# A change to a kernel

A Trainium2 kernel in raw Bass. Each change is traced through the code before it is run; then its result is given, and at the end why.

## The inputs

The reference program's inputs, by name, type and shape:

~~~text
L0_attn_x: float32 [1, 1024, 256]
L0_attn_wq: float32 [256, 256]
L0_attn_wk: float32 [256, 256]
L0_attn_wv: float32 [256, 256]
L0_attn_wo: float32 [256, 256]
L0_ffn_gate_weight: float32 [64, 256]
L0_ffn_w_gate: float32 [64, 256, 96]
L0_ffn_w_up: float32 [64, 256, 96]
L0_ffn_w_down: float32 [64, 96, 256]
~~~

## The kernel

This version passes the check below. Parts that the changes do not touch are left out, as marked.

~~~python
from contextlib import ExitStack
import concourse.bass as bass
from concourse import mybir
F32 = mybir.dt.float32
F32R = mybir.dt.float32r
BF16 = mybir.dt.bfloat16
I32 = mybir.dt.int32
U32 = mybir.dt.uint32
ALU = mybir.AluOpType
ACT = mybir.ActivationFunctionType
AX = mybir.AxisListType
P = 128
N = 1024
D = 256
NT = N // P
DC = D // P
H = 16
DK = D // H
HG = 4
G = H // HG
VW = 32
VC = 20
E = 64
K = 8
I = 96
W_ROW = DC * 2 * I
EXTRA = 32
EXTRA_BITS = 5
CAP = P + EXTRA
EG = 4
NG = E // EG
XR = 272
ID, SLOT_AT = D, D + K
XROWS = N * K + 2 * P
SPILL_UNITS = 2 * P
TURN = 21
SPILL_TURNS = 3
BIG = float(1 << 20)
SLOT_BASE = float(1 << 14)
GBUFS = 4
MASKED = -1.0e30
TAKEN = -3.0e38
EPS = 1e-5
LN_BATCHES = (0, 2, 5, NT)
BOUNDED = "the table is made of experts clamped to E - 1"
B_BANKS, PV_BANK, A_BANKS = (0, 1, 2), 3, (5, 6, 7)
RING, GU_BANKS, EXTRA_BANK = (0, 1, 2), (5, 3), 7
HALF = N // 2
CT = NT // 2
SLOTS = 3
STEPS = [(0, kt) for kt in reversed(range(CT))] + [(1, kt) for kt in reversed(range(NT))]
NS = len(STEPS)
MAXIMA_AT = ((-1, NS, 68), (0, CT, 176), (0, NS, 296), (1, NS, 464), (2, NS, 576))
SUMS_FROM = 16
OUT_START, LAST_OUT = 14, 36
NEG_LAG = 2
STAGE_DMAS = 5
BEFORE_EXPERTS = 2
def a_units(i):
    if i < CT:
        low, width = [], (i + 1) * P
    else:
        low, width = [((j,), 0, HALF, False) for j in range(HG)], (i + 1 - CT) * P
    heads = min(HG, HALF // width)
    return low + [(tuple(range(j, j + heads)), HALF if i >= CT else 0, width, True) for j in range(0, HG, heads)]
def queries(step):
    half, kt = STEPS[step]
    return max(kt * P, half * HALF), (half + 1) * HALF
def attention_order():
    stream = []
    for g in range(G):
        tiles = list(reversed(range(CT))) + list(reversed(range(CT, NT)))
        for n, i in enumerate(tiles):
            units = a_units(i)
            for u, (heads, _, width, _) in enumerate(units):
                stream.append((len(heads) * width // P, [("max", g, i, u)]))
                if u == min(NEG_LAG, len(units) - 1) and n == CT:
                    stream.append((0, [("neg", g, 0)]))
                if u == min(NEG_LAG, len(units) - 1) and n == 0 and g > 0:
                    stream.append((0, [("neg", g - 1, 1)]))
        if g == G - 1:
# ... lines 82 to 85 left out
    for g in range(-1, G + 1):
        for step in range(NS):
            for j in range(HG):
                here = at[(g, step, j)] = []
                if (step, j) == (7, HG - 1) and 0 <= g < G:
                    here += [("post", g, 0)]
                if (step, j) == (3, HG - 1) and g >= 1:
                    here += [("post", g - 1, 1)]
                if (g, step, j) == (1, 5, 3):
# ... lines 95 to 103 left out
                for (at_0, units_0), (at_1, units_1) in zip([((-1, 0), 0)] + marks, marks):
                    if at_0 < now <= at_1 or (at_0[1] == NS and (at_0[0] + 1, 0) < now <= at_1):
                        first = at_0[1] if at_0[0] == at_1[0] else 0
                        span = sum(weight[first:at_1[1]]) * HG
                        done = sum(weight[first:step]) * HG + weight[step] * (j + 1)
                        share = units_0 + (units_1 - units_0) * done // span
                        break
                while stream and (taken < share or stream[0][0] == 0):
                    work, units = stream.pop(0)
                    taken += work
                    here += units
    return at
def ring_order():
    order = [("x", 0, 0), ("x", 0, 1)]
    for n in range(NG):
        for p in range(2):
            order += [("x", n + 1, p)] if n + 1 < NG else []
            order += [("y", n, p)]
    return order
def build(nc, x, cos, sin, w_in, w_out, w_gu, w_down, out):
    ctx = ExitStack()
    with ctx:
        def sb(name, shape, dt=F32):
            return ctx.enter_context(nc.sbuf_tensor(name, shape, dt))
        def sem(name):
            return ctx.enter_context(nc.semaphore(name))
        def dram(name, shape, dt=F32):
            return nc.dram_tensor(name, shape, dt).ap()
        WIN = 3 * D + E
        LUMP = 2 * P
# ... lines 134 to 142 left out
        ident_b = sb("ident_b", [P, P], BF16)
        ones_b = sb("ones_b", [P, P], BF16)
        zero_b = sb("zero_b", [P, P], BF16)
        before_b = sb("before_b", [P, P], BF16)
        base_b = sb("base_b", [P, P], BF16)
        mask_kq = sb("mask_kq", [P, P], BF16)
        fill_b = sb("fill_b", [P, 512], BF16)
        zero = sb("zero", [P, 512])
        part = sb("part", [P, 1])
# ... lines 152 to 155 left out
        minus_half = sb("minus_half", [P, NT])
        v_aug = sb("v_aug", [P, NT, H, VC])
        mx = sb("mx", [P, 2, 2, HG, CT])
        mx_low = sb("mx_low", [P, 2, HG, CT])
        neg_hi = sb("neg_hi", [HG * CT, 2, 2, P], F32R)
        neg_lo = sb("neg_lo", [HG * CT, 2, 2, P], F32R)
        att_raw = sb("att_raw", [P, N])
        rec = sb("rec", [P, 4, HG])
        att = sb("att", [P, NT, D])
# ... lines 165 to 196 left out
        table_gi = sb("table_gi", [1, SPILL_UNITS, 3], I32)
        chosen_before = att_flat[:, 0:NT * E // 2].bitcast(BF16).rearrange("p (t e) -> p t e", e=E)
        attT_first = rows_sb[:, 0:N]
        attT = rows_sb[:, N:2 * N]
        front = ExitStack()
        def front_sb(name, shape, dt=F32):
            return front.enter_context(nc.sbuf_tensor(name, shape, dt))
# ... lines 204 to 210 left out
        front.close()
        probs = sb("probs", [P, 2, HG, HALF])
        g_second = sb("gate_up_second", [P, EG * W_ROW])
        d_second = sb("down_second", [P, EG * D])
# ... lines 215 to 226 left out
        slot1 = [second.enter_context(nc.sbuf_tensor(name, [P, 2, HG, HALF], F32R)) for name in ("qz1", "kz1")]
# ... lines 228 to 236 left out
        def hidden_part(n):
            return work[0:I, h_at + n * h_size:h_at + (n + 1) * h_size].rearrange("p (e n) -> p e n", e=2)
# ... lines 239 to 244 left out
        part_hi = third.enter_context(nc.sbuf_tensor("part_hi", [P, 2, 4, LUMP], F32R))
        part_lo = third.enter_context(nc.sbuf_tensor("part_lo", [P, 2, 4, LUMP], F32R))
# ... lines 247 to 250 left out
        ps = ctx.enter_context(nc.psum_tensor("ps", [P, 8, 512], F32))
# ... lines 252 to 257 left out
        s_vchain = sem("vector_chain")
# ... lines 259 to 278 left out
        s_ap = sem("a_unit_made")
# ... lines 280 to 286 left out
        s_acc = sem("att_out")
# ... lines 288 to 346 left out
        CONSTS = 11
        SPILL_LOADS = 16 * 3 * EG
        CLEARS = (4, 4, 2)
# ... lines 350 to 358 left out
        def a_bank(unit):
            return ps[:, A_BANKS[a_no[unit] % len(A_BANKS)], :]
        def b_no(g, step, j):
            return (g * NS + step) * HG + j
        def head_rows(tile, g, j, tile_no, rows_):
            c, t = divmod(tile_no, CT)
            return tile[g % SLOTS][0:rows_, c, j, t * P:(t + 1) * P]
        def ring_bank(kind, n, p):
            return ps[:, RING[ring_no[(kind, n, p)] % len(RING)], :]
        def wait_ring(eng, kind, n, p):
            turn = ring_no[(kind, n, p)] - len(RING)
            if turn >= 0:
                was, m, q = ring[turn]
                eng.wait_ge(s_Xe[q], m + 1) if was == "x" else eng.wait_ge(s_ye, 2 * m + q + 1)
        def gate_up_banks(p):
            return ps[0:I, GU_BANKS[p]:GU_BANKS[p] + 2, :]
        def token_half(tile, c, row=64):
            return tile[row:P, c, :, :].rearrange("p h n -> p (h n)")
        def loop_groups(eng, more, body):
            with eng.Fori(1, SPILL_TURNS + 1) as turn:
                with eng.If(turn <= more):
                    with eng.Fori(0, TURN) as u:
                        body(turn * TURN + u + (1 - TURN))
        def load_more(eng):
            return eng.value_load(steps_i[0:1, 0:1], min_val=0, max_val=SPILL_TURNS)
# ... lines 384 to 394 left out
            def store_parts(m):
                for w, (tile, ready) in enumerate(((part_hi, s_hi), (part_lo, s_lo))):
                    sp.wait_ge(ready, 2 * m + 2)
                    sp.dma_start(qk_parts[:, w, :].rearrange("(b p) n -> p b n", p=P)[:, :, m * LUMP:(m + 1) * LUMP],
                                 tile[:, m % 2, :, :].bitcast(F32)).then_inc(s_parts[m % 2], 16)
# ... lines 400 to 412 left out
            def place_negmax(g, c):
                sp.wait_ge(s_neg, neg_order.index((g, c)) + 1)
                for r, src in ((96, neg_hi), (97, neg_lo)):
                    sp.dma_start(qz[g % SLOTS][r:r + 1, c, :, :].bitcast(F32).rearrange("o h (i q) -> o (h i) q", q=P),
                                 src[:, g % 2, c, :].bitcast(F32)).then_inc(s_negd[g % SLOTS][c], 16)
# ... lines 418 to 428 left out
            def load_gate_up(n):
                sp.dma_start(wgu[n % 2], w_gu[n].rearrange("p e w -> p (e w)")).then_inc(s_wg[n % 2], 16)
            def load_down(n):
                sp.dma_start(wdn[n % 2][0:I, :], w_down[n].rearrange("i e d -> i (e d)")).then_inc(s_wd[n % 2], 16)
            def registers(table, top):
                _, v = nc.values_load_multi_w_load_instructions(
                    table, engines=[mybir.EngineType.SP], min_val=0, max_val=top,
                    skip_runtime_bounds_check_because=BOUNDED)
                return v
            def load_rows(n):
                b = n % 2
                at = registers(first_i[0:1, n * EG:(n + 1) * EG], N * K)
                for e in range(EG):
                    sp.dma_start(xe[b][:, e, :], xd[bass.ds(at[e], P), :]).then_inc(s_xm[b], 16)
                for e in range(EG):
                    sp.dma_start(xe[b][e * EXTRA:(e + 1) * EXTRA, EG, :],
                                 xd[bass.ds(at[e] + P, EXTRA), :]).then_inc(s_xx[b], 16)
# ... lines 446 to 501 left out
            def spill_group(s):
                sp.wait_ge(s_ssc, s * 16)
                sp.dma_start(drop_now[:, :], drop_spill[:, bass.ds(s, 1), :].rearrange("p s a -> p (s a)")).then_inc(s_spill, 16)
                load_spill(s)
# ... lines 506 to 526 left out
        def _(pool):
            chained = [0]
            def link(ins):
                chained[0] += 1
                ins.then_inc(s_pchain, 1)
                pool.wait_ge(s_pchain, chained[0])
# ... lines 533 to 537 left out
            def spare_keys(b, w):
                pool.memset(token_half(kz[b], w, 0).bitcast(F32), 1.0).then_inc(s_clear[b], 1)
            spare_keys(0, 0)
            for n, (lo, hi) in enumerate(zip(LN_BATCHES, LN_BATCHES[1:])):
                pool.wait_ge(s_var, hi)
                pool.tensor_tensor(rstd[:, lo:hi], var_eps[:, lo:hi], minus_half[:, lo:hi], ALU.pow).then_inc(s_rstd, 1)
                if n == 0:
                    spare_keys(0, 1)
                    pool.memset(ones[:, :], 1.0).then_inc(s_ones, 1)
            def constants(n):
                if n == 0:
                    link(pool.memset(ident_b[:, :], 0.0))
                    pool.affine_select(out=ident_b[:, :], in_=ident_b[:, :], compare_op=ALU.not_equal, fill=1.0, base=0,
                                       pattern=[[-1, P]], channel_multiplier=1).then_inc(s_const, 1)
                    pool.memset(ones_b[:, :], 1.0).then_inc(s_const, 1)
                    pool.memset(zero_b[:, :], 0.0).then_inc(s_const, 1)
                if n == 0:
                    pool.memset(chosen_before[:, 0, :], 0.0).then_inc(s_before, 1)
                if n == 1:
                    link(pool.memset(base_b[:, :], 0.0))
                    pool.affine_select(out=base_b[:, :], in_=base_b[:, :], compare_op=ALU.not_equal, fill=SLOT_BASE, base=0,
                                       pattern=[[-1, P]], channel_multiplier=1).then_inc(s_const, 1)
                    link(pool.memset(before_b[:, :], 1.0))
                    pool.affine_select(out=before_b[:, :], in_=before_b[:, :], compare_op=ALU.is_gt, fill=0.0, base=0,
                                       pattern=[[1, P]], channel_multiplier=-1).then_inc(s_const, 1)
                if n == 2:
# ... lines 564 to 566 left out
                if n == 3:
                    pool.memset(fill_b[:, :], 0.0).then_inc(s_const, 1)
                if n == 4:
                    pool.iota(part[:, :], [[0, 1]], base=0, channel_multiplier=1,
                              allow_small_or_imprecise_dtypes=True).then_inc(s_const, 1)
                    pool.iota(part_i[:, 0:1], [[0, 1]], base=0, channel_multiplier=1).then_inc(s_const, 1)
                    pool.iota(unit_at[:, :], [[EXTRA, SPILL_UNITS]], base=0, channel_multiplier=0,
                              allow_small_or_imprecise_dtypes=True).then_inc(s_const, 1)
                if n == 6:
                    link(pool.memset(rows[:, :, D:XR], 0.0))
                    pool.iota(rows[:, :, ID], [[P * K, NT]], base=0, channel_multiplier=K,
                              allow_small_or_imprecise_dtypes=True).then_inc(s_pad, 1)
                if n == 5 and VC > DK + 1:
                    link(pool.memset(v_aug[:, :, :, DK + 1:VC], 0.0))
                if n == 5:
                    pool.memset(v_aug[:, :, :, DK:DK + 1], 1.0).then_inc(s_const, 1)
            def add_choices(t):
                pool.wait_ge(s_chosen, t)
                pool.wait_ge(s_before, t)
                pool.tensor_tensor(chosen_before[:, t, :], chosen_before[:, t - 1, :], chosen[:, t - 1, :],
                                   ALU.add).then_inc(s_before, 1)
            for t in range(NT):
# ... lines 589 to 607 left out
            def scatter(source, at, signal):
                pool.indirect_dma_start(yd[:, :], bass.IndirectOffsetOnAxis(ap=at, axis=0), source, None,
                                        bounds_check=N * K - 1, oob_is_err=False).then_inc(signal, 16)
            for n in range(NG):
                b = n % 2
# ... lines 613 to 619 left out
            def spill_group(s):
                pool.wait_ge(s_sye, s + 1)
                pool.sem_inc(s_sbeg, 1)
                scatter(yx_sb[0], dst[:, 0, EG:EG + 1], s_ssc)
# ... lines 624 to 628 left out
        def _(act):
            act.dma_start(cos_sb[:, :, :], cos).then_inc(s_rope_tab, 16)
            act.dma_start(sin_sb[:, :, :], sin).then_inc(s_rope_tab, 16)
            act.wait_ge(s_zero, 1)
            def zeros(lo, hi, n):
                return zero[lo:hi, :].rearrange("p (a n) -> p a n", a=1).to_broadcast([hi - lo, n, 512])
            act.dma_start(xd[N * K:XROWS, :].rearrange("(a p) d -> p a d", p=P),
                          zero[:, 0:XR].rearrange("p (a n) -> p a n", a=1).to_broadcast([P, 2, XR])).then_inc(s_filled, 16)
            def spare_queries(b, w):
                act.activation(token_half(qz[b], w).rearrange("p (a n) -> p a n", n=512), zeros(64, P, HG),
                               ACT.Copy).then_inc(s_clear[b], 1)
            spare_queries(0, 0)
            spare_queries(0, 1)
            def xT_out(t):
                act.wait_ge(s_xT, t + 1)
                act.activation(xnT[:, :, t * P:(t + 1) * P],
                               ps[:, t % 2, 0:DC * P].rearrange("p (c n) -> p c n", n=P), ACT.Copy).then_inc(s_xTe, 1)
            def v_out(t):
                act.wait_ge(s_projv, t + 1)
                bank = ps[:, 4 + t % 2, :]
                act.activation(logits[:, t, :], bank[:, D:D + E], ACT.Copy)
                act.activation(v_aug[:, t, :, 0:DK], bank[:, 0:D].rearrange("p (h c) -> p h c", c=DK),
                               ACT.Copy).then_inc(s_vlog, 1)
            def hi_out(t):
                m = t // 2
                act.wait_ge(s_qkT, t + 1)
                if m >= 2:
                    act.wait_ge(s_parts[m % 2], 32 * (m // 2))
                act.activation(part_hi[:, m % 2, :, t % 2 * P:(t % 2 + 1) * P],
                               ps[:, 6 + t % 2, :].rearrange("p (b n) -> p b n", n=P), ACT.Copy).then_inc(s_hi, 1)
            xT_out(0)
            for t in range(NT):
# ... lines 661 to 666 left out
            spare_queries(1, 0)
            spare_queries(1, 1)
            for b in range(2):
                act.wait_ge(s_parts[b], 64)
            for w in range(2):
                act.activation(token_half(qz[2], w).rearrange("p (a n) -> p a n", n=512), zeros(64, P, HG), ACT.Copy)
                act.activation(token_half(kz[2], w).rearrange("p (a n) -> p a n", n=512), zeros(64, P, HG),
                               ACT.Copy, bias=1.0).then_inc(s_clear[2], 1)
            def exps(g, step, j):
                if (g, step) > (0, 1):
                    act.wait_ge(s_pv, g * NS + step - 1)
                lo, hi = queries(step)
                n = b_no(g, step, j)
                act.wait_ge(s_bp, n + 1)
                act.activation(probs[:, step % 2, j, lo % HALF:HALF],
                               ps[:, B_BANKS[n % len(B_BANKS)], lo % HALF:HALF],
                               ACT.Exp, scale=DK ** -0.5).then_inc(s_be, 1)
            def att_out(g, q):
                act.wait_ge(s_pv, g * NS + (CT, NS)[q])
                if g >= 1:
                    act.wait_ge(s_ap, a_no[("post", g - 1, q)] + 1)
                act.activation(att_raw[:, q * HALF:(q + 1) * HALF], ps[:, PV_BANK + q, :], ACT.Copy).then_inc(s_acc, 1)
            def tanh(n, p, width):
                act.wait_ge(s_gu, n * 2 + p + 1)
                act.activation(th[p][:, :, 0:width], gate_up_banks(p)[:, :, 0:width], ACT.Tanh,
                               scale=0.5).then_inc(s_th, 1)
            def xT_pair(n):
                act.wait_ge(s_X, n * 2 + 1)
                if n >= 2:
                    act.wait_ge(s_gu, 2 * n - 3)
                act.activation(xT[n % 2][:, 0:2, :, 0:P],
                               ring_bank("x", n, 0).rearrange("p (e c n) -> p e c n", e=2, c=DC),
                               ACT.Copy).then_inc(s_Xe[0], 1)
            def result(n, p):
                b = n % 2
                act.wait_ge(s_dn, n * 2 + p + 1)
                if p == 0 and n >= 2:
                    act.wait_ge(s_ysc[b], 16 * (EG + 1) * (n // 2))
                bank = ring_bank("y", n, p)
                for e in range(2):
                    i = 2 * p + e
                    last = act.activation(y_sb[b][:, i * D:(i + 1) * D], bank[:, e * D:(e + 1) * D], ACT.Copy)
                last.then_inc(s_ye, 1)
            def spare_result(n):
                act.wait_ge(s_dnx, n + 1)
                act.activation(yx_sb[n % 2], ps[:, EXTRA_BANK, D:2 * D], ACT.Copy).then_inc(s_yxe, 1)
            def spill_group(s):
                act.wait_ge(s_sgu, s + 1)
                act.activation(spill_th, ps[0:I, GU_BANKS[0], 0:2 * EG * EXTRA].rearrange("p (e w n) -> p e w n", e=EG, w=2)
                               [:, :, 0, :], ACT.Tanh, scale=0.5).then_inc(s_sth, 1)
                act.wait_ge(s_sdn, s + 1)
                act.wait_ge(s_sdst, s + 1)
                if isinstance(s, int):
                    act.wait_ge(s_ysc[0], 16 * (EG + 1) * NG // 2)
                else:
                    act.wait_ge(s_ssc, s * 16)
                act.activation(yx_sb[0], ps[:, EXTRA_BANK, D:2 * D], ACT.Copy).then_inc(s_sye, 1)
            def experts():
                xT_pair(0)
                for n in range(NG):
                    if n == 1:
                        act.wait_ge(s_d, 1)
                        act.activation(logits[:, :, :], logits[:, :, :], ACT.Exp).then_inc(s_e, 1)
                    tanh(n, 0, CAP)
                    tanh(n, 1, CAP)
                    if n + 1 < NG:
                        xT_pair(n + 1)
                    result(n, 0)
                    result(n, 1)
                    spare_result(n)
                spill_group(0)
                act.wait_ge(s_table, 2)
                more = load_more(act)
                loop_groups(act, more, spill_group)
            for g in range(G):
                if g == BEFORE_EXPERTS:
                    att_out(g - 1, 1)
                    experts()
                for step in range(NS):
                    for j in range(HG):
                        exps(g, step, j)
                    if step == 1 and g > 0 and g != BEFORE_EXPERTS:
                        att_out(g - 1, 1)
                    if step == CT + 1:
                        att_out(g, 0)
            att_out(G - 1, 1)
            act.wait_ge(s_aT, 1)
            act.activation(attT[:, HALF:N], ps[:, 0, :], ACT.Copy).then_inc(s_aTe, 1)
        @block.tensor
        def _(pe):
            def x_transpose(t):
                pe.wait_ge(s_xn, t + 1)
                if t >= 2:
                    pe.wait_ge(s_xTe, t - 1)
                for c in range(DC):
                    last = pe.transpose(ps[:, t % 2, c * P:(c + 1) * P], rows[:, t, c * P:(c + 1) * P], ident[:, :])
                last.then_inc(s_xT, 1)
            def project(t):
                pe.wait_ge(s_xTe, t + 1)
                if t >= 2:
                    pe.wait_ge(s_rope, 3 * (t - 1))
                for c in range(DC):
                    last = pe.matmul(ps[:, 2 + t % 2, 0:2 * D], xnT[:, c, t * P:(t + 1) * P],
                                     w_in_sb[:, c, 0:2 * D], start=(c == 0), stop=(c == DC - 1))
                last.then_inc(s_proj, 1)
            def project_v(t):
                if t >= 2:
                    pe.wait_ge(s_vlog, t - 1)
                for c in range(DC):
                    last = pe.matmul(ps[:, 4 + t % 2, 0:WIN - 2 * D], xnT[:, c, t * P:(t + 1) * P],
                                     w_in_sb[:, c, 2 * D:WIN], start=(c == 0), stop=(c == DC - 1))
                last.then_inc(s_projv, 1)
            def qk_transpose(t):
                pe.wait_ge(s_rot, t + 1)
                if t >= 2:
                    pe.wait_ge(s_lo, t - 1)
                for b in range(4):
                    last = pe.transpose(ps[:, 6 + t % 2, b * P:(b + 1) * P], qk_rot[:, t % 2, b * P:(b + 1) * P],
                                        ident[:, :])
                last.then_inc(s_qkT, 1)
            pe.wait_ge(s_ident, 1)
            x_transpose(0)
            pe.wait_ge(s_wqk, 16)
            for t in range(NT):
                if t + 1 < NT:
                    x_transpose(t + 1)
                project(t)
                if t == 0:
                    pe.wait_ge(s_wload, 32)
                if t >= 1:
                    qk_transpose(t - 1)
                project_v(t)
            qk_transpose(NT - 1)
            pe.wait_ge(s_const, CONSTS)
            def counts():
                pe.wait_ge(s_chosen, NT)
                pe.wait_ge(s_before, NT)
                everywhere = chosen[:, :, :].rearrange("p t e -> p (t e)")
                pe.matmul(ps[:, 3, 0:E], ones_b[:, :], chosen_before[:, NT - 1, :], start=True, stop=False)
                pe.matmul(ps[:, 3, 0:E], ones_b[:, :], chosen[:, NT - 1, :], start=False, stop=True)
                pe.matmul(ps[:, 4, :], before_b[:, :], everywhere, start=True, stop=False)
                pe.matmul(ps[:, 4, :], base_b[:, :], everywhere, start=False, stop=False)
                pe.matmul(ps[:, 4, :], ones_b[:, :], chosen_before[:, :, :].rearrange("p t e -> p (t e)"),
                          start=False, stop=True).then_inc(s_cnt, 1)
            counts()
            pe.wait_ge(s_lo, NT)
            def a_free(unit):
                n = a_no[unit]
                if n >= len(A_BANKS):
                    pe.wait_ge(s_ad, n - len(A_BANKS) + 1)
                return a_bank(unit)
            def max_scores(g, i, u):
                heads, lo, width, diagonal = a_units(i)[u]
                if u == 0:
                    for c in range(1 if i < CT else 2):
                        pe.wait_ge(s_staged[g % SLOTS][c], 16 * STAGE_DMAS * (g // SLOTS + 1))
                    pe.wait_ge(s_clear[g % SLOTS], CLEARS[g % SLOTS])
                bank = a_free(("max", g, i, u))
                for n, j in enumerate(heads):
                    last = pe.matmul(bank[:, n * width:(n + 1) * width], head_rows(qz, g, j, i, 96),
                                     kz[g % SLOTS][0:96, lo // HALF, j, 0:width], start=True, stop=True,
                                     skip_group_check=True)
                    if diagonal:
                        last = pe.matmul(bank[:, (n + 1) * width - P:(n + 1) * width], mask_kq[:, :], ident_b[:, :],
                                         start=False, stop=True, skip_group_check=True)
                last.then_inc(s_ap, 1)
            def neg_transpose(g, c):
                bank = a_free(("neg", g, c))
                if c == 1:
                    pe.wait_ge(s_mx, g + 1)
                else:
                    pe.wait_ge(s_ad, a_no[("max", g, 0, 0)] + 1)
                pe.transpose(bank[0:HG * CT, 0:P], mx[:, g % 2, c, :, :].rearrange("p h i -> p (h i)"),
                             ident[:, :]).then_inc(s_ap, 1)
            def scores(g, step, j):
                half, kt = STEPS[step]
                lo, hi = queries(step)
                n = b_no(g, step, j)
                if n >= len(B_BANKS):
                    pe.wait_ge(s_be, n - len(B_BANKS) + 1)
                a = lo % HALF
                bank = ps[:, B_BANKS[n % len(B_BANKS)], :]
                last = pe.matmul(bank[:, a:HALF], head_rows(kz, g, j, kt, P), qz[g % SLOTS][:, half, j, a:HALF],
                                 start=True, stop=True, skip_group_check=True)
                if lo == kt * P:
                    last = pe.matmul(bank[:, a:a + P], ident_b[:, :], mask_kq[:, :], start=False, stop=True,
                                     skip_group_check=True)
                last.then_inc(s_bp, 1)
            def pv(g, step):
                half, kt = STEPS[step]
                lo, hi = queries(step)
                pe.wait_ge(s_be, b_no(g, step, HG - 1) + 1)
                if step in (0, CT):
                    if g >= 1:
                        pe.wait_ge(s_acc, 2 * (g - 1) + half + 1)
                    pe.matmul(ps[:, PV_BANK + half, :], zero_b[:, :], fill_b[:, :], start=True, stop=True)
                for j in range(HG):
                    last = pe.matmul(ps[VW * j:VW * j + VC, PV_BANK + half, lo % HALF:HALF],
                                     v_aug[:, kt, g * HG + j, :], probs[:, step % 2, j, lo % HALF:HALF],
                                     start=False, stop=True, skip_group_check=True)
                last.then_inc(s_pv, 1)
            def post(g, q):
                bank = a_free(("post", g, q))
                pe.wait_ge(s_acc, 2 * g + q + 1)
                for t in range(4):
                    last = pe.transpose(bank[:, t * P:(t + 1) * P], att_raw[:, (4 * q + t) * P:(4 * q + t + 1) * P],
                                        ident[:, :])
                last.then_inc(s_ap, 1)
            def spread_columns(q):
                bank = a_free(("table", q))
                pe.wait_ge(s_ones, 1)
                pe.wait_ge(s_spread, 1)
                lo, hi = ((0, 2 * SPILL_UNITS), (2 * SPILL_UNITS, 3 * SPILL_UNITS))[q]
                pe.matmul(bank[:, 0:hi - lo], ones[:, :], spread[:, lo:hi], start=True, stop=True).then_inc(s_ap, 1)
            def att_transpose(c, t):
                bank = a_free(("att", c, t))
                pe.wait_ge(s_att, (4, 2 * G - 1)[c])
                pe.transpose(bank[:, 0:P], att[:, t, c * P:(c + 1) * P], ident[:, :]).then_inc(s_ap, 1)
            def out_part(c, t):
                bank = a_free(("out", c, t))
                pe.wait_ge(s_ad, a_no[("att", c, t)] + 1)
                pe.matmul(bank[:, 0:D], (attT_first, attT)[c][:, t * P:(t + 1) * P], w_out_sb[:, c, :],
                          start=True, stop=True).then_inc(s_ap, 1)
            def transpose_pair(n, p):
                if p == 0:
                    pe.wait_ge(s_xm[n % 2], 16 * EG * (n // 2 + 1))
                wait_ring(pe, "x", n, p)
                bank = ring_bank("x", n, p)
                for e in range(2):
                    for c in range(DC):
                        last = pe.transpose(bank[:, (2 * e + c) * P:(2 * e + c + 1) * P],
                                            xe[n % 2][:, 2 * p + e, c * P:(c + 1) * P], ident[:, :])
                last.then_inc(s_X, 1)
            def transpose_spare(n):
                pe.wait_ge(s_xx[n % 2], 16 * EG * (n // 2 + 1))
                if n >= 2:
                    pe.wait_ge(s_yxe, n - 1)
                for c in range(DC):
                    last = pe.transpose(ps[:, EXTRA_BANK, c * P:(c + 1) * P],
                                        xe[n % 2][:, EG, c * P:(c + 1) * P], ident[:, :])
                last.then_inc(s_Xx, 1)
# ... lines 908 to 923 left out
            def down(n, p):
                pe.wait_ge(s_h, n * 2 + p + 1)
                wait_ring(pe, "y", n, p)
                bank = ring_bank("y", n, p)
                for e in range(2):
                    last = pe.matmul(bank[:, e * D:(e + 1) * D], hh[p][:, e, 0:P],
                                     wdn[n % 2][0:I, (2 * p + e) * D:(2 * p + e + 1) * D], start=True, stop=True)
                last.then_inc(s_dn, 1)
            def spare_down(n):
                pe.wait_ge(s_Xxe, min(n + 2, NG))
                for e in range(EG):
                    last = pe.matmul(ps[EXTRA * e:EXTRA * (e + 1), EXTRA_BANK, D:2 * D], hh[e // 2][:, e % 2, P:CAP],
                                     wdn[n % 2][0:I, e * D:(e + 1) * D], start=True, stop=True, skip_group_check=True)
                last.then_inc(s_dnx, 1)
            def spill_group(s):
# ... lines 939 to 949 left out
                for e in range(EG):
                    for w in range(2):
                        at_bank = (2 * e + w) * EXTRA
                        for c in range(DC):
                            at = e * W_ROW + (2 * c + w) * I
                            last = pe.matmul(ps[0:I, GU_BANKS[0], at_bank:at_bank + EXTRA], wgu[0][:, at:at + I],
                                             xT[0][:, e, c, P:CAP], start=(c == 0), stop=(c == DC - 1),
                                             skip_group_check=True)
                last.then_inc(s_sgu, 1)
                pe.wait_ge(s_sh, s + 1)
                for e in range(EG):
                    last = pe.matmul(ps[EXTRA * e:EXTRA * (e + 1), EXTRA_BANK, D:2 * D], spill_h[:, e, :],
                                     wdn[0][0:I, e * D:(e + 1) * D], start=True, stop=True, skip_group_check=True)
                last.then_inc(s_sdn, 1)
            def experts():
# ... lines 965 to 967 left out
                transpose_spare(0)
                pe.wait_ge(s_acc, 2 * BEFORE_EXPERTS)
                for n in range(NG):
                    gate_up(n, 0)
# ... lines 972 to 989 left out
            for g in range(-1, G + 1):
                if g == BEFORE_EXPERTS:
                    pv(g - 1, NS - 1)
                    experts()
                for step in range(NS):
                    half, kt = STEPS[step]
                    if step in (0, CT) and 0 <= g < G:
                        pe.wait_ge(s_negd[g % SLOTS][half], 32 * (g // SLOTS + 1))
                    if step == 0 and g == 0:
                        pe.wait_ge(s_smap, 1)
                    for j in range(HG):
                        if 0 <= g < G:
                            scores(g, step, j)
                        for kind, *what in a_at[(g, step, j)]:
                            make[kind](*what)
                        if j == 1 and 0 <= g < G and step >= 1:
                            pv(g, step - 1)
                        if j == 1 and g >= 1 and g != BEFORE_EXPERTS and step == 0:
                            pv(g - 1, NS - 1)
            pe.wait_ge(s_att, 2 * G)
# ... lines 1010 to 1013 left out
            for m in range(CT // 2):
                for t in (2 * m, 2 * m + 1):
                    last = pe.matmul(ps[:, 1 + m, t % 2 * D:(t % 2 + 1) * D], attT[:, (CT + t) * P:(CT + t + 1) * P],
                                     w_out_sb[:, 1, :], start=True, stop=True)
                last.then_inc(s_op, 1)
        @block.vector
        def _(dve):
            chained = [0]
            def link(ins):
                chained[0] += 1
                ins.then_inc(s_vchain, 1)
                dve.wait_ge(s_vchain, chained[0])
            def measure(t):
                dve.wait_ge(s_x[t], 16)
                link(dve.bn_stats(stats[:, t, :], x_sb[:, t, :]))
                link(dve.bn_aggr(moments[:, t, :], stats[:, t, :]))
                dve.tensor_scalar(var_eps[:, t:t + 1], moments[:, t, 1:2], EPS, None, ALU.add).then_inc(s_var, 1)
            def normalise(t):
                dve.wait_ge(s_rstd, sum(t >= border for border in LN_BATCHES))
                dve.tensor_scalar(rows[:, t, 0:D], x_sb[:, t, :], moments[:, t, 0:1], rstd[:, t:t + 1],
                                  ALU.subtract, ALU.mult).then_inc(s_xn, 1)
# ... lines 1035 to 1040 left out
                def table(tab):
                    return tab[:, t, :].rearrange("p (a c) -> p a c", a=1).to_broadcast([P, heads, DK])
# ... lines 1043 to 1047 left out
            def lo_out(t):
                m = t // 2
                dve.wait_ge(s_hi, t + 1)
                if m >= 2:
                    dve.wait_ge(s_parts[m % 2], 32 * (m // 2))
                here = slice(t % 2 * P, (t % 2 + 1) * P)
                dve.tensor_tensor(part_lo[:, m % 2, :, here], ps[:, 6 + t % 2, :].rearrange("p (b n) -> p b n", n=P),
                                  part_hi[:, m % 2, :, here].bitcast(F32), ALU.subtract).then_inc(s_lo, 1)
            def top(t):
                dve.wait_ge(s_vlog, t + 1)
                dve.max(top_v[:, t, :], logits[:, t, :]).then_inc(s_top, 1)
            def replace(t):
                dve.wait_ge(s_top, t + 1)
                dve.match_replace(slot_map[:, t, :], top_v[:, t, :], logits[:, t, :], TAKEN).then_inc(s_rep, 1)
            def choose(t):
                dve.wait_ge(s_rep, t + 1)
                dve.tensor_tensor(chosen[:, t, :], slot_map[:, t, :], logits[:, t, :], ALU.not_equal).then_inc(s_chosen, 1)
# ... lines 1065 to 1071 left out
            for t in range(NT):
                rotate(t)
                if t + LN_BATCHES[1] + 1 < NT:
                    normalise(t + LN_BATCHES[1] + 1)
                if t >= 2:
                    choose(t - 2)
                if t >= 1:
                    top(t - 1)
                    lo_out(t - 1)
                    replace(t - 1)
            top(NT - 1)
            choose(NT - 2)
            replace(NT - 1)
            choose(NT - 1)
            lo_out(NT - 1)
            def by_expert(vector):
                return vector[:, :].rearrange("p (a e) -> p a e", a=1).to_broadcast([P, NT, E])
            dve.wait_ge(s_const, CONSTS)
            def count_and_map():
                dve.wait_ge(s_cnt, 1)
                dve.wait_ge(s_ones, 1)
                counted = ps[:, 4, :].rearrange("p (t e) -> p t e", e=E)
                link(dve.tensor_copy(cnt[:, :], ps[:, 3, 0:E]))
                link(dve.tensor_tensor_scan(c_end[:, :], ones[:, 0:E], cnt[:, :], 0.0, ALU.mult, ALU.add))
                link(dve.scalar_tensor_tensor(first_row[:, :], c_end[:, :], 1.0, cnt[:, :], ALU.add, ALU.subtract))
                link(dve.tensor_tensor(slot_map[:, :, :], counted, by_expert(first_row), ALU.add))
                dve.sem_inc(s_smap, 1)
                dve.wait_ge(s_pad, 1)
                for t in range(NT):
                    dve.max(slot_f[:, t, :], slot_map[:, t, :]).then_inc(s_slotf, 1)
                    dve.max(rows[:, t, SLOT_AT:SLOT_AT + K], slot_map[:, t, :]).then_inc(s_row, 1)
                    dve.wait_ge(s_slotf, t + 1)
                    dve.tensor_scalar(slot_i[:, t, :], slot_f[:, t, :], -1.0 - SLOT_BASE, None, ALU.add).then_inc(s_sloti, 1)
            count_and_map()
            def differences():
                dve.tensor_tensor(logits[:, :, :], logits[:, :, :], top_v[:, :, 0:1].to_broadcast([P, NT, E]),
                                  ALU.subtract).then_inc(s_d, 1)
            def weights():
                dve.wait_ge(s_e, 1)
                link(dve.tensor_tensor(logits[:, :, :], logits[:, :, :], chosen[:, :, :], ALU.mult))
                link(dve.tensor_reduce(top_s[:, :], logits[:, :, :], AX.X, ALU.add))
                link(dve.reciprocal(top_r[:, :], top_s[:, :]))
            def weights_of_rank(k, part):
                if part == 0:
                    link(dve.tensor_tensor(same, slot_map[:, :, :], slot_f[:, :, k:k + 1].to_broadcast([P, NT, E]),
                                           ALU.is_equal))
                    link(dve.tensor_tensor(same, same, logits[:, :, :], ALU.mult))
                else:
                    link(dve.tensor_reduce(w_now[:, :], same, AX.X, ALU.add))
                    link(dve.scalar_tensor_tensor(w_rank[:, :, k], w_now[:, :], 0.5, top_r[:, :], ALU.mult, ALU.mult))
# ... lines 1122 to 1154 left out
            def spill_units():
                link(dve.tensor_tensor(picked, vectors[:, :, :], ident[:, 0:E].rearrange("p (a e) -> p a e", a=1)
                                       .to_broadcast([P, 4, E]), ALU.mult))
                link(dve.tensor_reduce(columns[:, :], picked, AX.X, ALU.add))
                link(dve.tensor_scalar(rest, unit_at[:, :], columns[:, 1:2], None, ALU.is_ge))
                link(dve.scalar_tensor_tensor(inside, unit_at[:, :], columns[:, 0:1], rest, ALU.is_ge, ALU.subtract))
                for a, column in enumerate((part[:, 0:1], columns[:, 2:3], columns[:, 3:4])):
                    last = dve.tensor_scalar(spread[:, a * SPILL_UNITS:(a + 1) * SPILL_UNITS], inside, column, None, ALU.mult)
                last.then_inc(s_spread, 1)
# ... lines 1164 to 1186 left out
            def use_max(g, i, u):
                unit = ("max", g, i, u)
                heads, _, width, diagonal = a_units(i)[u]
                bank = a_bank(unit)[:, 0:len(heads) * width].rearrange("p (h n) -> p h n", n=width)
                here = slice(heads[0], heads[-1] + 1)
                dve.wait_ge(s_ap, a_no[unit] + 1)
                best = mx[:, g % 2, i // CT, here, i % CT] if diagonal else mx_low[:, g % 2, here, i % CT]
                dve.tensor_reduce(best, bank, AX.X, ALU.max).then_inc(s_ad, 1)
                if i == CT and u == len(a_units(i)) - 1:
                    dve.wait_ge(s_ad, a_no[unit] + 1)
                    dve.tensor_tensor(mx[:, g % 2, 1, :, :], mx[:, g % 2, 1, :, :], mx_low[:, g % 2, :, :],
                                      ALU.max).then_inc(s_mx, 1)
            def use_neg(g, c):
                unit = ("neg", g, c)
                dve.wait_ge(s_ap, a_no[unit] + 1)
                if g >= 2:
                    dve.wait_ge(s_negd[g - 2][c], 32)
                bank = a_bank(unit)[0:HG * CT, 0:P]
                link(dve.tensor_scalar(neg_hi[:, g % 2, c, :], bank, -1.0, None, ALU.mult))
                dve.scalar_tensor_tensor(neg_lo[:, g % 2, c, :], bank, -1.0, neg_hi[:, g % 2, c, :].bitcast(F32),
                                         ALU.mult, ALU.subtract).then_inc(s_neg, 1)
                dve.wait_ge(s_neg, neg_order.index((g, c)) + 1)
                dve.sem_inc(s_ad, 1)
            def use_post(g, q):
                unit = ("post", g, q)
                dve.wait_ge(s_ap, a_no[unit] + 1)
                bank = a_bank(unit).rearrange("p (t h c) -> p t h c", h=HG, c=VW)
                link(dve.reciprocal(rec[:, :, :].rearrange("p t (h a) -> p t h a", a=1), bank[:, :, :, DK:DK + 1]))
                dve.tensor_tensor(
                    att[:, 4 * q:4 * q + 4, g * HG * DK:(g + 1) * HG * DK].rearrange("p t (h c) -> p t h c", c=DK),
                    bank[:, :, :, 0:DK],
                    rec[:, :, :].rearrange("p t (h a) -> p t h a", a=1).to_broadcast([P, 4, HG, DK]),
                    ALU.mult).then_inc(s_att, 1)
                dve.wait_ge(s_att, 2 * g + q + 1)
                dve.sem_inc(s_ad, 1)
            summed, projected = [0], {}
            def use_att(c, t):
                unit = ("att", c, t)
                if (c, t) == (0, 0):
                    dve.wait_ge(s_scat, 16 * NT * K)
                dve.wait_ge(s_ap, a_no[unit] + 1)
                dve.tensor_copy((attT_first, attT)[c][:, t * P:(t + 1) * P], a_bank(unit)[:, 0:P]).then_inc(s_ad, 1)
            def use_out(c, t):
                unit = ("out", c, t)
                dve.wait_ge(s_ap, a_no[unit] + 1)
                if summed[0]:
                    dve.wait_ge(s_rsum, summed[0])
                projected[t] = a_no[unit] + 1
                dve.tensor_tensor(x_sb[:, t, :], a_bank(unit)[:, 0:D], x_sb[:, t, :], ALU.add).then_inc(s_ad, 1)
            def hidden(n, p):
                dve.wait_ge(s_th, n * 2 + p + 1)
                if n >= 1:
                    dve.wait_ge(s_dn, 2 * n + p - 1)
                    dve.wait_ge(s_dnx, n)
                bank = gate_up_banks(p)
                dve.scalar_tensor_tensor(sg[p][:, :, :], th[p][:, :, :], 1.0, bank[:, :, 0:CAP],
                                         ALU.add, ALU.mult).then_inc(s_sg, 1)
                dve.wait_ge(s_sg, n * 2 + p + 1)
                dve.tensor_tensor(hh[p][:, :, :], sg[p][:, :, :], bank[:, :, CAP:2 * CAP], ALU.mult).then_inc(s_h, 1)
            def xT_pair(n):
                dve.wait_ge(s_X, n * 2 + 2)
                if n >= 2:
                    dve.wait_ge(s_gu, 2 * n - 2)
                dve.tensor_copy(xT[n % 2][:, 2:4, :, 0:P], ring_bank("x", n, 1)
                                .rearrange("p (e c n) -> p e c n", e=2, c=DC)).then_inc(s_Xe[1], 1)
            def xT_spare(n):
                dve.wait_ge(s_Xx, n + 1)
                if n >= 2:
                    dve.wait_ge(s_gu, 2 * n - 2)
                dve.tensor_copy(xT[n % 2][:, :, :, P:CAP].rearrange("p e c n -> p c e n"),
                                ps[:, EXTRA_BANK, 0:D].rearrange("p (c e n) -> p c e n", c=DC, e=EG)).then_inc(s_Xxe, 1)
            def address(n):
                if n == 0:
                    dve.wait_ge(s_drop, 2 * (EG + 1))
                dve.wait_ge(s_xm[n % 2], 16 * EG * (n // 2 + 1))
                dve.wait_ge(s_xx[n % 2], 16 * EG * (n // 2 + 1))
                if n >= 4:
                    dve.wait_ge(s_ysc[n % 2], 16 * (EG + 1) * (n // 2 - 1))
                own = at_slot[:, n, :].rearrange("p (e a) -> p e a", a=1).to_broadcast([P, EG + 1, K])
                link(dve.tensor_tensor(later[:, :, :], xe[n % 2][:, :, SLOT_AT:SLOT_AT + K], own, ALU.is_gt))
                link(dve.tensor_reduce(rank[:, :], later[:, :, :], AX.X, ALU.add))
                link(dve.tensor_tensor(rank[:, :], rank[:, :], xe[n % 2][:, :, ID], ALU.add))
                dve.tensor_tensor(dst[:, n % 4, :], rank[:, :], drop[:, n, :], ALU.add).then_inc(s_dst, 1)
# ... lines 1270 to 1351 left out
def kernel(**inputs):
# ... lines 1353 to 1359 left out
    sin = np.repeat(np.sin(ang), 2, axis=1).astype(f32) * np.tile(np.array([-1, 1], f32), DK // 2)
    def by_tile(a):
        return np.ascontiguousarray(a.reshape(NT, P, DK).transpose(1, 0, 2))
# ... lines 1363 to 1373 left out
    args = [nc.dram_tensor(k, v.shape, mybir.dt.from_np(v.dtype), kind="ExternalInput").ap() for k, v in arrays.items()]
    out = nc.dram_tensor("out", (N, D), F32, kind="ExternalOutput").ap()
# ... lines 1376 to 1379 left out
~~~

## The check

Each version is built for the chip and then run in the instruction-level simulator with its race detector on. The run must end, and the outputs must be finite and agree with the reference within bounds. A version can fail by a data race, a semaphore race, a deadlock, NaN or inf, wrong values, a read of memory that it has not written, or a refusal by the build. The simulator fills memory that was never written with NaN and refuses most reads of bytes that still belong to an earlier tile. The race detector takes semaphore waits and drains, with what follows from them, as order. Queue order serves between TensorE's matmuls and transposes, except in the row-tile case below; on another engine it does not order a compute instruction's write after an earlier compute instruction's read, whatever the distance. It also counts as data races, when nothing orders them, two engines on one PSUM bank and 32-partition quadrant, reads included; two matmuls from different row tiles of one tiling mode into one bank and quadrant; and two Pool instructions in which different Q7 cores both read or both write the same 16 partitions, the cores being counted from each operand's start partition. A wait on an engine's compute instruction covers its earlier compute instructions. Most reads of SBUF or PSUM bytes last written under another tensor's name are refused, padding included.

## Change 1, to the kernel above

~~~diff
--- before.py
+++ after.py
@@ -43,7 +43,7 @@
 EPS = 1e-5
 LN_BATCHES = (0, 2, 5, NT)
 BOUNDED = "the table is made of experts clamped to E - 1"
-B_BANKS, PV_BANK, A_BANKS = (0, 1, 2), 3, (5, 6, 7)
+B_BANKS, PV_BANK, A_BANKS = (0, 1, 2), 3, (4, 5, 6, 7)
 RING, GU_BANKS, EXTRA_BANK = (0, 1, 2), (5, 3), 7
 HALF = N // 2
 CT = NT // 2
@@ -685,7 +685,7 @@
                 act.wait_ge(s_pv, g * NS + (CT, NS)[q])
                 if g >= 1:
                     act.wait_ge(s_ap, a_no[("post", g - 1, q)] + 1)
-                act.activation(att_raw[:, q * HALF:(q + 1) * HALF], ps[:, PV_BANK + q, :], ACT.Copy).then_inc(s_acc, 1)
+                act.activation(att_raw[:, q * HALF:(q + 1) * HALF], ps[:, PV_BANK, :], ACT.Copy).then_inc(s_acc, 1)
             def tanh(n, p, width):
                 act.wait_ge(s_gu, n * 2 + p + 1)
                 act.activation(th[p][:, :, 0:width], gate_up_banks(p)[:, :, 0:width], ACT.Tanh,
@@ -745,9 +745,9 @@
                 for step in range(NS):
                     for j in range(HG):
                         exps(g, step, j)
-                    if step == 1 and g > 0 and g != BEFORE_EXPERTS:
+                    if step == 0 and g > 0 and g != BEFORE_EXPERTS:
                         att_out(g - 1, 1)
-                    if step == CT + 1:
+                    if step == CT:
                         att_out(g, 0)
             att_out(G - 1, 1)
             act.wait_ge(s_aT, 1)
@@ -857,11 +857,11 @@
                 lo, hi = queries(step)
                 pe.wait_ge(s_be, b_no(g, step, HG - 1) + 1)
                 if step in (0, CT):
-                    if g >= 1:
-                        pe.wait_ge(s_acc, 2 * (g - 1) + half + 1)
-                    pe.matmul(ps[:, PV_BANK + half, :], zero_b[:, :], fill_b[:, :], start=True, stop=True)
+                    if g >= 1 or half == 1:
+                        pe.wait_ge(s_acc, 2 * g + half)
+                    pe.matmul(ps[:, PV_BANK, :], zero_b[:, :], fill_b[:, :], start=True, stop=True)
                 for j in range(HG):
-                    last = pe.matmul(ps[VW * j:VW * j + VC, PV_BANK + half, lo % HALF:HALF],
+                    last = pe.matmul(ps[VW * j:VW * j + VC, PV_BANK, lo % HALF:HALF],
                                      v_aug[:, kt, g * HG + j, :], probs[:, step % 2, j, lo % HALF:HALF],
                                      start=False, stop=True, skip_group_check=True)
                 last.then_inc(s_pv, 1)
~~~

### Trace

1. The diff, hunk by hunk.
- `A_BANKS` goes from (5, 6, 7) to (4, 5, 6, 7). This alters `a_bank` (index `a_no % 4`) and the distance in `a_free`. `B_BANKS` and `PV_BANK` stay.
- `att_out` reads `ps[:, PV_BANK, :]`, bank 3, for both q. Bank 4 was q = 1's.
- ACT order: `att_out(g - 1, 1)` moves from after step 1 to after step 0, and `att_out(g, 0)` from after step 5 to after step 4.
- `pv`: the zeroing matmul and the accumulation use bank 3 for both halves. The wait becomes `s_acc >= 2 * g + half` when `g >= 1 or half == 1`.

2. Constants. CT = 4, NT = 8, NS = 12, HG = 4, G = 4. STEPS 0..3 are half 0 and 4..11 are half 1. `att_out(g, q)` is the (2g+q+1)-th increment of `s_acc`.

3. Does the single PV bank get reused too early? `pv(0, 0)` has no `s_acc` wait and is the bank's first PV use. `pv(0, 4)` waits `s_acc >= 1`, which is att_out(0,0). `pv(1, 0)` waits 2, att_out(0,1). `pv(1, 4)` waits 3. `pv(3, 4)` waits 7, att_out(3,0). Each is exactly the read of the previous contents, so the write follows the read. In the other direction, att_out(g,0) waits `s_pv >= 12g + 4`, which is through pv(g,3), and att_out(g,1) waits 12g + 12, through pv(g,11). Both directions hold.

4. Can that tighter coupling deadlock? Trip g = 0: PE issues `pv(0, 4)` in step 5 after `scores(0,5,1)`, waiting for exps of step 4 and `s_acc >= 1`. ACT runs exps(0,4,0..3), which need `s_pv >= 3` and the step 4 scores, already issued. Then it runs att_out(0,0), needing `s_pv >= 4`. pv(0,3) is issued in step 4 at j = 1, ahead of pv(0,4), so ACT proceeds and PE is released.
Trip g = 1: pv(0,11) is issued in (1, 0) at j = 1. ACT runs exps(1,0,*), needing `s_pv >= 11`, then att_out(0,1), needing 12. pv(1,0), issued in step 1, waits for `s_acc >= 2` and finds it.
Trip g = 3, last: att_out(3,0) after step 4 also waits for ("post", 2, 0), issued at (2, 7, 3). Earlier, att_out(2,1) waits for ("post", 1, 1), issued at (2, 3, 3). No cycle among these.

5. The experts' boundary. At g = 2 ACT runs att_out(1,1), and PE runs pv(1,11) then `pe.wait_ge(s_acc, 2 * BEFORE_EXPERTS)`, 4, which is att_out(1,1). pv(2,0) afterwards needs 4, already there. `GU_BANKS` are 5 and 3, so `gate_up_banks(1)` is banks 3 and 4, and bank 4 is now also an A bank. Entering the experts, the wait that frees A banks would be in the left-out part of `experts` or `gate_up`, and it is not guessed at. Leaving them, `down(NG-1, 1)` waits `s_h` for the last `hidden`, whose reads follow the last tanh by `s_th`. A later A unit in bank 4 is therefore ordered after the experts' readers.

6. Who else uses bank 4 outside attention? `project_v` writes `4 + t % 2`, read by `v_out` and signalled by `s_vlog`. The last on bank 4 is t = 6. PE's wait `s_chosen >= NT` in `counts` implies all of `top`, each of which waited `s_vlog`, so those reads are over.
`counts` writes `ps[:, 4, :]` with three matmuls and increments `s_cnt`. DVE, in `count_and_map`, waits `s_cnt`, copies bank 3, runs a scan and a subtract, and then reads the bank: `slot_map ... counted, by_expert(first_row)` with `counted = ps[:, 4, :]`. After that comes `dve.sem_inc(s_smap, 1)`.

7. Does a write of bank 4 by an A unit wait for that read? The only printed PE wait on it is `if step == 0 and g == 0: pe.wait_ge(s_smap, 1)`. PE's loop begins at g = -1, and `for kind, *what in a_at[(g, step, j)]` is outside the `0 <= g < G` test. `MAXIMA_AT` starts with `(-1, NS, 68)`, so 68 work units of maxima are issued during g = -1, before g = 0 reaches the `s_smap` wait.
The stream begins with g = 0, tile 3: width 512, one head per unit, four units of weight 4. The first is ("max", 0, 3, 0). Parts of `attention_order` and the `a_no` table are left out, but the printed stream puts this unit first, number 0, and `A_BANKS[0 % 4]` is bank 4. Even with other numbering, 68 units of work cover well over four bank turns, so bank 4 is certainly written in g = -1.

8. Which waits stand before that matmul? After `counts()`: `s_lo >= 8`, set by `lo_out(7)`, which DVE runs before `count_and_map`. In `max_scores`: `s_staged[0][0]` at 80 and `s_clear[0]` at 4. The clears come from ACT's `spare_queries` and Pool's `spare_keys`, neither after the count. `a_free` waits only when n >= 4, so numbers 0 to 3 wait for nothing.
The staging body is left out. The data it moves are `qk_parts`, which follow `s_hi` and `s_lo`, both ahead of the count. No printed line makes them follow `s_smap`.

9. Could PE's own order help? It orders the new matmul after the `counts` matmuls, but not after another engine's read. The wait on `s_smap` comes later on PE. `use_max` of unit 0 is queued on DVE behind `count_and_map`, yet its `s_ad` only releases unit 4. So PE's `start=True` write of bank 4, all 128 partitions and 512 columns, and DVE's read of `counted` have no order between them. The old rotation began at bank 5 and never came to 4; bank 4 was first written again by `pv(0, 4)`, after `s_smap`.

10. What would it do? The Trainium skill's PSUM page says that engines on one bank × quadrant must be held apart by semaphores; a TensorE write against a VectorE read there is a collision. If the staging DMAs are slow, DVE may finish first and the numbers may come out right, but the race detector looks at order, not timing. Wrong slots are only possible, while the missing order is there on every schedule.

11. Other places, briefly. `neg_transpose`, `post`, `att_transpose` and `out_part` all take banks through `a_free` at distance 4, matching four banks, so each reuse waits for its own reader. The last output uses banks 0 to 2, unaffected. Bank 3 in `counts` is read by DVE before `s_smap`, and its next writer, `pv(0, 0)`, is after that wait. All operands stay legal: fp32 PSUM, one bank each.

12. Weighing. The merged PV bank is correctly paired and does not deadlock. The added A bank is the fault: bank 4 still holds the expert counts when g = -1's maxima start. The forecast is a data race on PSUM bank 4 between PE's first max unit and DVE's read in `count_and_map`. The remaining doubt is an unseen wait in staging that would order them.

Verdict before the run: it fails with a data race (chance of passing: 6 in 100).

### Result

The version failed with a data race.

~~~text
PsumBankConflict: PSUM bank conflict (core 0): DVE READ(ps) and the earlier PE WRITE(ps) both use PSUM bank 4, partitions 0-31, and nothing orders them: the earlier instruction is PE instruction #87 and engine DVE is only synchronized with PE instructions through #85.
Prior Instruction I-3300 :  PE Matmult out=[dt.float32@ps_set+2432:[[4096, 128], [1, 128]]] in=[dt.bfloat16@ident_b_set:[[128, 128], [1, 128]], dt.bfloat16@mask_kq_set:[[128, 128], [1, 128]]] start_tensor_calc=False stop_tensor_calc=True tile_size=(128, 128) tile_position=(0, 0)  update:S[a_unit_made]++1
Current Instruction I-5872 : DVE TensorTensor wait:S[vector_chain]>=19 out=[dt.float32@routing_set+512:[[1024, 128], [1, 512]]] in=[dt.float32@ps_set+2048:[[4096, 128], [1, 512]], dt.float32@first_row_set:[[64, 128], [0, 8], [1, 64]]] op=AluOpType.add  update:S[vector_chain]++1
~~~

## Trying a fix

Steps 7 and 9 found this. PE #87, writing `ps_set+2432`, is the first maxima unit's mask matmul, in columns 384 to 511 of bank 4; DVE I-5872 reads `counted` at `ps_set+2048`. PE must wait for `s_smap` before any A unit, whatever its number.

~~~diff
--- before.py
+++ after.py
@@ -811,4 +811,5 @@
             counts()
             pe.wait_ge(s_lo, NT)
+            pe.wait_ge(s_smap, 1)
             def a_free(unit):
                 n = a_no[unit]
~~~

`s_smap` is raised after the chained read of bank 4, and what DVE needs before it, `s_const`, `s_cnt` and `s_ones`, does not depend on a maxima unit. The wait therefore closes the race without a printed cycle, and adds no space. The remaining risk is the left-out entry to `experts`: its wait must cover bank 4 too, which a wait on the last A unit's `s_ad` likely does. Chance of passing: 87 in 100.

The patched version passed the check.

The pass confirms that the wait on `s_smap` cures the race in the simulator; the patched version was not run on a chip. It gives up the overlap of units 0 to 3 with the setup before `s_smap`; unit 4 and those after it already waited for `s_ad`, which DVE raises only after `count_and_map`. Unit 0 is the first to take bank 4, so the wait has to stand before it, and PE's order then puts every later A unit behind it too. The forecast's wait at the entry to `experts` was a guess at left-out lines.

## Why change 1 failed

The deciding rule comes from the message and the Trainium skill's PSUM page: two engines on one bank and quadrant need a semaphore between them. Before the change the maxima used banks 5 to 7, and bank 4 was next written by `pv(0, 4)`, after the `s_smap` wait.

A chip is exposed too: the overlap raises `PSUM_COLLISION` and spoils the read, and a write landing earlier replaces the counts with scores (not run).

The trace in hindsight. The forecast before the first run was right. Steps 7 to 9 decided it, and they hold.

Recounted: the 68 work units are 18 max units and one neg, 19 turns over four banks. Steps 3 and 4 recount correctly (`s_acc` values 1, 2, 3, 7; `s_pv` 12g + 4 and 12g + 12).

Step 8 left the staging body open, and step 7 the `a_no` table. The message settles what mattered in both: a max unit wrote bank 4 with nothing ordering it against DVE's read. Step 9's place of `use_max` behind `count_and_map` follows from printed lines: `count_and_map()` is called before `use_max` is defined. Step 5's entry to the experts rests on left-out lines; the patched version shares it and passes, which settles the simulator only.

To carry over. When a PSUM bank is added to a rotation, list every other read and write of that bank, one-off setup included, and check that semaphores order each one by another engine against the rotation's turns. The first turn on the bank needs special care, since it waits for no earlier unit.
